# A change to a kernel

A Trainium2 kernel in raw Bass. Each change is traced through the code before it is run; then its result is given, and at the end why.

## The inputs

From the reference program:

~~~python
kernel_name = 'mk_adj_resnorm_d4_adj_r2_622e81'
~~~

The reference program's inputs, by name, type and shape:

~~~text
x: float32 [2048, 256]
adj: float32 [2048, 2048]
L0_gnn_W_stack: float32 [2, 256, 512]
L1_gnn_W: float32 [256, 256]
L2_gnn_W_neigh: float32 [256, 256]
L2_gnn_b_neigh: float32 [256]
L2_gnn_W_self: float32 [256, 256]
L2_gnn_b_self: float32 [256]
L3_gnn_W1: float32 [256, 128]
L3_gnn_b1: float32 [128]
L3_gnn_W2: float32 [128, 256]
L3_gnn_b2: float32 [256]
~~~

## The kernel

This version passes the check below. Parts that the changes do not touch are left out, as marked.

~~~python
from contextlib import ExitStack
import concourse.bass as bass
from concourse import mybir
F32 = mybir.dt.float32
F32R = mybir.dt.float32r
I32 = mybir.dt.int32
BF16 = mybir.dt.bfloat16
ALU = mybir.AluOpType
ACT = mybir.ActivationFunctionType
AX = mybir.AxisListType
P = 128
LN_EPS = 1e-5
DEG_EPS = 1e-5
SLOPE = 0.01
def before(b, u, n=1):
    for _ in range(n):
        b, u = (b, 0) if u else (b - 2, 1)
    return b, u
def inside(b, u, tiles):
    return not isinstance(b, int) or 0 <= b + u < tiles
# ... lines 21 to 24 left out
        self.sem, self.base = sem, base
def ge(eng, signal, count):
    if isinstance(count, int) and count <= 0:
        return
    if isinstance(signal, Signal):
        eng.wait_ge(signal.sem, count + signal.base)
    else:
        eng.wait_ge(signal, count)
def alone(eng, passed):
    eng.sem_inc(passed, 1)
def adjacency_resnet(nc, x, adj, w_gat, w_gcn, w_neigh, b_neigh, w_self, b_self, w1, b1, w2, b2, out):
    N, D = x.shape
    NT = N // P
    KT = D // P
    CH = 512
    NCH = N // CH
    TPC = CH // P
# ... lines 42 to 44 left out
    QUARTERS = 4
    PIECES = [(q * TPC, (q + 1) * TPC) for q in range(NCH - 1)] + [(NT - TPC, NT - 2), (NT - 2, NT)]
    HID = w1.shape[1]
# ... lines 48 to 57 left out
    ctx = ExitStack()
    with ctx:
        def sem(name):
            return ctx.enter_context(nc.semaphore(name))
# ... lines 62 to 69 stand in the diff
        w3bl = sb("w3bl", [P, D], F32R)
        ident = sb("ident", [P, P])
        identr = sb("identr", [P, P], F32R)
# ... lines 73 to 76 left out
        zb = [sb(f"zb{u}", [P, D]) for u in range(2)]
# ... lines 78 to 85 left out
        mv = sb("mv", [P, NT, 2])
        sd = sb("sd", [P, NT])
        rstd = sb("rstd", [P, NT])
# ... lines 89 to 107 left out
        bout = sb("bout", [P, D])
# ... lines 109 to 135 left out
        gat.close()
        pm = sb("pm", [P, NT, 2 * D], F32R)
        quick = ExitStack()
        at16 = [sb(f"at16_{r}", [P, NT, P], BF16, quick) for r in range(RING)]
        adjr = sb("adjr", [P, NT, N], F32R, quick)
        quick.close()
# ... lines 142 to 147 stand in the diff
        nat_all = sb("nat", [P, NCH, CH], F32, turned)
        nat = [nat_all[:, c, :] for c in range(NCH)]
        turned.close()
        gring = [sb(f"general_stationary{u}", [P, N], F32R, slow) for u in range(2)]
        gringh = [gring[0][:, c * CH:(c + 1) * CH] for c in range(NCH)]
        gringl = [gring[1][:, c * CH:(c + 1) * CH] for c in range(NCH)]
        slow.close()
        scores = ctx.enter_context(nc.psum_tensor("scores", [P, N], F32))
        tb = [ctx.enter_context(nc.psum_tensor(f"tb{i}", [P, CH], F32)) for i in range(2)]
        ob0 = ctx.enter_context(nc.psum_tensor("ob0", [P, CH], F32))
        xb0 = ctx.enter_context(nc.psum_tensor("xb0", [P, CH], F32))
        ob = [ob0, scores[:, 0:CH]]
        xb = [xb0, scores[:, CH:2 * CH]]
# ... lines 161 to 166 stand in the diff
        s_cst = sem("constants_ready")
        s_x = [sem(f"features_loaded_{g}") for g in range(NCH)]
        s_wraw = sem("weights_loaded")
# ... lines 170 to 191 left out
                def s(name, total):
                    return counter(f"gat_{name}", total)
# ... lines 194 to 251 left out
        class Agg:
            def __init__(self, name, width, proj, norm, load_self, last):
                def s(what, total):
                    return counter(f"agg_{what}", total)
# ... lines 256 to 265 left out
                self.mm = s("sums_done", 4 * NT)
# ... lines 267 to 269 left out
                self.y = s("residual_added", NT * norm)
                self.stat = s("statistics", NT * norm)
                self.mv = s("mean_variance", NT * norm)
# ... lines 273 to 279 stand in the diff
                self.prj = s("projection_done", NT * bool(proj))
                self.pk = s("projection_kept", NT * bool(proj))
                self.rt = s("self_term_ready", NT * c)
                self.rout = s("self_term_stored", 16 * NT * c)
                self.ph = sem(f"agg_moving_hi_{name}")
                self.pl = sem(f"agg_moving_lo_{name}")
                self.done = sem(f"agg_tile_sums_done_{name}")
        C = Agg("block1", D, (w2h, w2l, KT, 2 * D), True, False, False)
        Dg = Agg("block2", D, (w3ah, w3al, KT, HID), True, True, False)
        E = Agg("block3a", HID, None, False, False, False)
        F = Agg("block3b", HID, (w3bh, w3bl, 1, D), True, False, True)
        aggs = [C, Dg, E, F]
        s_bt = sem("block3_biases_loaded")
        s_last = sem("block1_last_tile_chunks_done")
        s_self = sem("self_loops_ready")
# ... lines 295 to 300 stand in the diff
            bank = xb[t % 2] if isinstance(t, int) and t >= NT - 4 else xb0
            return bank[:, 0:D], bank[:, D:2 * D]
        def middle(eng, slot):
            with eng.Fori(2, NT // 2 - 1) as half:
                slot(2 * half, 0)
                slot(2 * half, 1)
# ... lines 307 to 312 left out
        def _(sp):
            per_k = "(k p) n -> p k n"
            for g in range(NCH):
                sp.dma_start(keep[:, g * TPC:(g + 1) * TPC, :], x_all[:, g * TPC:(g + 1) * TPC, :]).then_inc(s_x[g], 16)
# ... lines 317 to 402 left out
            def stages(quick):
                for k, a in enumerate(aggs):
# ... lines 405 to 407 left out
                    if k == 0:
                        sp.wait_ge(n_prj, NT)
                        sp.dma_start(bout[:, :], b2[None, :].to_broadcast([P, D])).then_inc(s_bt, 16)
                        sp.dma_start(bhid[:, :], b1[None, :].to_broadcast([P, HID])).then_inc(s_bt, 16)
                    def load_res(b, u):
# ... lines 413 to 426 stand in the diff
                    def store_self(b, u):
                        t = b + u
# ... lines 429 to 435 stand in the diff
                    def slot(b, u, fin=True):
                        if a.last:
                            if inside(*before(b, u, 4), NT):
                                store(*before(b, u, 4))
                            load_res(b, u)
                            return
                        if fin:
                            store(*before(b, u, 2))
                        load_res(b, u)
                        if quick and a is C and b + u + 2 * RING < NT:
                            turn_halves(b + u + 2 * RING)
                        if fin:
                            store_self(*before(b, u, 2))
# ... lines 449 to 463 left out
                    for u in range(2):
                        if a is C:
                            ge(sp, C.y, NT - 1 + u)
                            ge(sp, C.out[u], 16)
                            sp.dma_start(xres[u][:, :], xs_rows[u]).then_inc(Dg.xres[u].sem, 16)
                            ge(sp, C.rout, 16 * (u + 1))
                            sp.dma_start(rin[u][:, :], rs_rows[u]).then_inc(Dg.rin[u].sem, 16)
# ... lines 471 to 494 left out
        def _(pool):
# ... lines 496 to 503 left out
            def widen(t):
# ... lines 505 to 515 left out
                for q in range(QUARTERS):
                    js = slice(q * NT // QUARTERS, (q + 1) * NT // QUARTERS)
                    nc.gpsimd.tensor_copy(adjr[:, t, js.start * P:js.stop * P],
                                          at16[r][:, js, :].rearrange("p a i -> p (a i)")).then_inc(s_conv, 1)
            for l, g in enumerate(G):
# ... lines 521 to 531 left out
                def mask(b, u):
                    t = b + u
                    ge(pool, g.adj[u], 8 * b + 16)
                    for c in range(NCH):
                        ge(pool, g.ex, 4 * t + c + 1)
                        cs = slice(c * CH, (c + 1) * CH)
                        nc.gpsimd.tensor_tensor(prob[u][:, cs], prob[u][:, cs], arow[u][:, cs],
                                                ALU.mult).then_inc(g.msk.sem, 1)
                def residual(b, u):
# ... lines 541 to 543 left out
                    nc.gpsimd.tensor_tensor(zb[u][:, :], zb[u][:, :], keep[:, t, :], ALU.add).then_inc(g.zx.sem, 1)
                def keep_rows(b, u):
                    if l < LAYERS - 1:
                        ge(pool, g.new, b + u + 1)
                        alone(pool, passed["gpsimd"])
                        nc.gpsimd.tensor_copy(keep[:, b + u, :], xs[u][:, :]).then_inc(g.rows.sem, 1)
                def slot(b, u, main=True, nxt=True, av=True, fin=True):
                    if fin:
                        keep_rows(*before(b, u, 2))
                    if nxt:
                        query(*after(b, u))
                    if main:
                        mask(b, u)
                    if av:
                        residual(*before(b, u))
# ... lines 559 to 574 left out
            def term(a, b, u):
                t = b + u
                if a is not F:
                    ge(pool, a.r, t + 1)
                if a is Dg:
                    ge(pool, a.rin[u], 8 * b + 16)
                    nc.gpsimd.tensor_tensor(zb[u][:, :], zb[u][:, :], rin[u][:, :], ALU.add).then_inc(a.rb.sem, 1)
                elif a is E:
                    nc.gpsimd.tensor_tensor(zb[u][:, 0:HID], zb[u][:, 0:HID], bhid[:, :], ALU.add).then_inc(a.rb.sem, 1)
# ... lines 584 to 596 stand in the diff
                ge(pool, s_loop, t - 1)
# ... lines 598 to 604 stand in the diff
                    if t:
# ... lines 606 to 612 stand in the diff
                general()
            with pool.Else():
                exact()
        @block.scalar
        def _(act):
            def copy(dst, src, **kw):
                return nc.scalar.activation(dst, src, ACT.Copy, **kw)
            def features(i):
                for k in range(KT):
                    act.wait_ge(s_x0t, KT * i + k + 1)
                    copy(xtall_h[:, k, i * CH:(i + 1) * CH], tb[k][:, :]).then_inc(s_x0h, 1)
            def weights():
                act.wait_ge(s_wraw, 5 * 16)
                copy(w1h[:, :, :], w1_raw).then_inc(s_wh, 1)
                copy(w3ah[:, :, :], w3a_raw).then_inc(s_wh, 1)
                copy(w3bh[:, :], w3b_raw).then_inc(s_wh, 1)
                for k in range(KT):
                    act.wait_ge(s_w2t, k + 1)
                    copy(w2h[:, k, :], tb[k][:, :]).then_inc(s_w2h, 1)
            features(0)
            act.wait_ge(s_wgraw[0], 16)
            copy(wg_h[:, :, :], wg_raw).then_inc(s_wgh[0], 1)
            features(1)
            def n_deviation(t):
                ge(act, G[-1].mv, t + 1)
                nc.scalar.activation(sd[:, bass.ds(t, 1)], mv[:, t, 1:2], ACT.Sqrt, bias=eps[:, :]).then_inc(s_sd0, 1)
            def n_hi(t, u):
                act.wait_ge(n_xtr, t + 1)
                ge(act, n_prj, t - 1)
                copy(xt_h[u][:, :, :], n_banks(t)[0].rearrange("p (k i) -> p k i", k=KT)).then_inc(n_xth, 1)
            def n_moving(t, u):
# ... lines 644 to 646 left out
                copy(pm[:, t, 0:D], n_banks(t)[1], scale=dinv[:, bass.ds(t, 1)]).then_inc(n_ph, 1)
            def layer(l, g, previous):
                def weight_hi(n):
                    act.wait_ge(s_wgraw[n], 16)
                    ge(act, g.prod, 4 * NCH + 1)
                    copy(wg_h[:, :, :], wg_raw).then_inc(s_wgh[n], 1)
                act.sem_inc(g.kept.sem, 1)
                def group(i):
                    ge(act, g.kept, i + 1)
                    for o in range(KT):
                        ge(act, g.prod, 4 * i + o + 2)
                        copy(wht_g[:, o, :], scores[:, o * CH:(o + 1) * CH]).then_inc(g.staged.sem, 1)
# ... lines 659 to 714 left out
                def cast_halves(b, u):
                    if l == 0:
# ... lines 717 to 720 left out
                        for h in range(2):
                            hs = slice(h * N // 2, (h + 1) * N // 2)
# ... lines 723 to 785 left out
            _, hi, lo_half = last_layer
            def keep_adj(t, c):
# ... lines 788 to 790 left out
                copy(adjt[:, t, c * CH:(c + 1) * CH], tb[c % 2][:, :]).then_inc(C.kept.sem, 1)
# ... lines 792 to 804 left out
            def parts(k, a, quick):
                w, prev = a.w, aggs[k - 1] if k else None
                def bank(b, u):
                    return sums[(b + u) % BANKS] if quick else ob[u]
                def split(q):
                    js = slice(*PIECES[q])
                    if quick and a is F:
                        act.wait_ge(Dg.done, NT)
                    elif quick and q < NCH - 1:
                        act.wait_ge(s_last, q + 1)
                    elif quick:
                        act.wait_ge(C.done, NT)
# ... lines 817 to 823 stand in the diff
                        kt = a.proj[2]
                        ge(act, a.xtr, t + 1)
                        ge(act, a.prj, t - 1)
                        copy(xt_h[u][:, 0:kt, :], xb[u][:, 0:kt * P].rearrange("p (k i) -> p k i", k=kt))\
                            .then_inc(a.xth.sem, 1)
                def lo_half(b, u):
                    t = b + u
                    if quick:
                        act.wait_ge(a.done, t + 1)
# ... lines 833 to 841 left out
                    copy(tmp[:, 0:w], bank(b, u)[:, w:2 * w], **kw).then_inc(a.tmp.sem, 1)
                def deviation(b, u):
                    t = b + u
                    if a.norm:
                        ge(act, a.mv, t + 1)
                        nc.scalar.activation(sd[:, u:u + 1], mv[:, u, 1:2], ACT.Sqrt, bias=eps[:, :])\
                            .then_inc(a.sd.sem, 1)
                def keep_proj(b, u):
                    t = b + u
                    if a.proj and not a.last:
                        width = min(D, a.proj[3])
                        ge(act, a.prj, t + 1)
                        alone(act, passed["scalar"])
                        if quick and a is Dg:
                            act.wait_ge(s_conv, QUARTERS * NT)
                            copy(pme[:, t, 0:HID], jb[u][:, 0:HID]).then_inc(a.pk.sem, 1)
# ... lines 858 to 863 stand in the diff
                        keep_adj(q, c)
                for k, a in enumerate(aggs):
                    split, rows_hi, lo_half, deviation, keep_proj = parts(k, a, False)
                    def hi(t, c):
# ... lines 868 to 872 left out
                        copy(gringh[c], adjt[:, t, c * CH:(c + 1) * CH]).then_inc(a.ah.sem, 1)
                    def slot(b, u, main=True, nxt=True, ep=True, fin=True):
                        t = b + u
                        p, pp = before(b, u), before(b, u, 2)
                        if fin:
                            rows_hi(*pp)
                        if ep:
                            lo_half(*p)
                        if main:
                            hi(t, 2)
                        if a is not F and ep:
                            deviation(*p)
                        if a is F and inside(*before(b, u, 3), NT):
                            deviation(*before(b, u, 3))
                        if main:
                            hi(t, 3)
                        if fin:
                            keep_proj(*pp)
                        if nxt:
                            hi(t + 1, 0)
                            hi(t + 1, 1)
# ... lines 894 to 909 left out
            def exact():
                for k, a in enumerate(aggs):
                    _, rows_hi, lo_half, deviation, keep_proj = parts(k, a, True)
                    split = parts(k + 1, aggs[k + 1], True)[0] if not a.last else None
                    def slot(b, u, ep=True, fin=True):
                        p, pp = before(b, u), before(b, u, 2)
                        if ep:
# ... lines 917 to 944 stand in the diff
                        split(4)
                    else:
                        lo_half(NT - 2, 0)
# ... lines 948 to 973 left out
        def _(dve):
            dve.wait_ge(s_id, 2)
            nc.vector.tensor_copy(identr[:, :], ident[:, :]).then_inc(s_idr, 1)
            def rest(dst, v, h):
                return nc.vector.tensor_tensor(dst, v, h.bitcast(F32), ALU.subtract)
            def features(i):
                for k in range(KT):
                    dve.wait_ge(s_x0h, KT * i + k + 1)
                    gs = slice(i * CH, (i + 1) * CH)
                    rest(xtall_l[:, k, gs], tb[k][:, :], xtall_h[:, k, gs]).then_inc(s_x0l, 1)
            def weights():
                dve.wait_ge(s_wh, 3)
                rest(w1l[:, :, :], w1_raw, w1h[:, :, :]).then_inc(s_wl, 1)
                rest(w3al[:, :, :], w3a_raw, w3ah[:, :, :]).then_inc(s_wl, 1)
                rest(w3bl[:, :], w3b_raw, w3bh[:, :]).then_inc(s_wl, 1)
                for k in range(KT):
                    dve.wait_ge(s_w2h, k + 1)
                    rest(w2l[:, k, :], tb[k][:, :], w2h[:, k, :]).then_inc(s_w2l, 1)
# ... lines 992 to 1018 left out
            def layer(l, g, previous):
# ... lines 1020 to 1146 left out
                def rows_lo(b, u):
                    if l < LAYERS - 1:
                        t = b + u
                        ge(dve, g.xth, t + 1)
                        cols = bass.ts(t, P)
                        rest(xtall_l[:, :, cols], xb0[:, 0:D].rearrange("p (k i) -> p k i", k=KT),
                             xtall_h[:, :, cols]).then_inc(g.xtl.sem, 1)
                def slot(b, u, main=True, av=True, fin=True, turned=True, last=False):
                    p, pp = before(b, u), before(b, u, 2)
# ... lines 1156 to 1260 left out
            def parts(k, a, quick):
                w, prev = a.w, aggs[k - 1] if k else None
                def bank(b, u):
                    return sums[(b + u) % BANKS] if quick else ob[u]
# ... lines 1265 to 1271 stand in the diff
                        kt = a.proj[2]
                        ge(dve, a.xth, t + 1)
                        ge(dve, a.prj, t - 1)
                        rest(xt_l[u][:, 0:kt, :], xb[u][:, 0:kt * P].rearrange("p (k i) -> p k i", k=kt),
                             xt_h[u][:, 0:kt, :]).then_inc(a.xtl.sem, 1)
                def total(b, u):
# ... lines 1278 to 1281 left out
                    dst, o = zb[u][:, 0:w], bank(b, u)[:, 0:w]
                    if a is F:
                        ge(dve, a.xtr, t - 1)
                        dst = rin[u][:, 0:w]
                    if a in (C, Dg):
                        d = dinv if a is C else rdeg
                        nc.vector.scalar_tensor_tensor(dst, o, d[:, bass.ds(t, 1)], tmp[:, 0:w],
                                                       ALU.mult, ALU.add).then_inc(a.r.sem, 1)
                    else:
                        nc.vector.tensor_tensor(dst, o, tmp[:, 0:w], ALU.add).then_inc(a.r.sem, 1)
                    if quick and a is C:
                        dve.wait_ge(s_self, t + 1)
                        ge(dve, a.r, t + 1)
# ... lines 1295 to 1301 stand in the diff
                        else:
                            last = prev if prev.norm else aggs[k - 2]
                            ge(dve, last.out[u], 8 * NT)
                            ge(dve, last.xtr, NT)
                def residual(b, u):
                    with_residual(b, u)
                    if a.norm:
                        statistics(b, u)
                        mean_variance(b, u)
                def with_residual(b, u):
                    t = b + u
                    if a is C and quick:
# ... lines 1314 to 1323 stand in the diff
                        ge(dve, a.prj, t + 1)
                        ge(dve, a.new, t - 1)
                        nc.vector.tensor_tensor(zb[u][:, :], jb[u][:, 0:D], xres[u][:, :], ALU.add)\
                            .then_inc(a.y.sem, 1)
                    else:
                        ge(dve, a.xres[u], 8 * b + 16)
                        nc.vector.scalar_tensor_tensor(zb[u][:, :], zb[u][:, :], 0.0, xres[u][:, :],
                                                       ALU.max, ALU.add).then_inc(a.y.sem, 1)
                def statistics(b, u):
                    t = b + u
                    ge(dve, a.y, t + 1)
                    nc.vector.bn_stats(stats[u][:, :], zb[u][:, :]).then_inc(a.stat.sem, 1)
                def mean_variance(b, u):
                    t = b + u
                    ge(dve, a.stat, t + 1)
                    ge(dve, a.sd, t - 1)
                    alone(dve, passed["vector"])
                    nc.vector.bn_aggr(mv[:, u, :], stats[u][:, :]).then_inc(a.mv.sem, 1)
                def norm(b, u):
                    if a.norm:
                        inverse(b, u)
                        normed(b, u)
                def inverse(b, u):
                    t = b + u
                    ge(dve, a.sd, t + 1)
                    nc.vector.reciprocal(rstd[:, u:u + 1], sd[:, u:u + 1]).then_inc(a.rstd.sem, 1)
# ... lines 1350 to 1355 stand in the diff
                    ge(dve, a.out[u], 8 * b)
                    nc.vector.tensor_scalar(xs[u][:, :], zb[u][:, :], mv[:, u, 0:1], rstd[:, u:u + 1],
                                            ALU.subtract, ALU.mult).then_inc(a.new.sem, 1)
                def self_term(b, u):
                    t = b + u
                    if a is C:
                        ge(dve, a.prj, t + 1)
# ... lines 1363 to 1366 left out
                def moving_lo(b, u):
                    t = b + u
                    if quick and a is Dg:
                        ge(dve, a.pk, t + 1)
                        dve.wait_ge(s_emov, t)
                        rest(part[:, :], jb[u][:, 0:HID], pme[:, t, 0:HID]).then_inc(s_part, 1)
                        dve.wait_ge(s_part, t + 1)
                        nc.vector.tensor_tensor(pme[:, t, HID:2 * HID], jb[u][:, HID:2 * HID], part[:, :], ALU.add)\
                            .then_inc(s_emov, 1)
                steps = (with_residual, statistics, mean_variance, inverse, normed, moving_lo)
                return split, rows_lo, total, residual, norm, self_term, steps
            def general():
                for k, a in enumerate(aggs):
                    split, rows_lo, total, residual, norm, self_term, _ = parts(k, a, False)
                    def lo(t, c):
# ... lines 1382 to 1384 left out
                        rest(gringl[c], adjt[:, t, c * CH:(c + 1) * CH], gringh[c]).then_inc(a.al.sem, 1)
                    def slot(b, u, main=True, nxt=True, ep=True, fin=True):
                        t = b + u
                        p, pp = before(b, u), before(b, u, 2)
                        if fin:
                            rows_lo(*pp)
                        if ep:
                            total(*p)
                        if main:
                            lo(t, 2)
                        e = before(b, u, 3) if a is F else p
                        ended = inside(*e, NT) if a is F else ep
                        if ended:
                            residual(*e)
                        if main:
                            lo(t, 3)
                        if ended:
                            norm(*e)
                        if fin:
                            self_term(*pp)
                        if nxt:
                            lo(t + 1, 0)
                            lo(t + 1, 1)
# ... lines 1408 to 1418 left out
                    slot(NT - 2, 1, nxt=False)
                    slot(NT, 0, main=False, nxt=False)
# ... lines 1421 to 1426 stand in the diff
                    with_residual, statistics, mean_variance, inverse, normed, moving_lo = steps
                    split = parts(k + 1, aggs[k + 1], True)[0] if not a.last else None
                    def slot(b, u, ep=True, fin=True):
# ... lines 1430 to 1451 stand in the diff
                            if fin:
                                residual(*pp)
                            return
                        if fin:
                            rows_lo(*pp)
                        if ep:
                            residual(*p)
                            norm(*p)
# ... lines 1460 to 1477 stand in the diff
                        residual(NT - 2, 0)
                        split(3)
                        residual(NT - 2, 1)
                        split(4)
                    else:
                        total(NT - 2, 0)
                        rows_lo(NT - 4, 1)
# ... lines 1485 to 1514 left out
        def _(pe):
            def mm(o, l, r, start, stop):
                return nc.tensor.matmul(o, l, r, start=start, stop=stop)
            def exact3(o, pairs):
                terms = [p for sh, sl, mh, ml in pairs for p in ((sh, mh), (sh, ml), (sl, mh))]
# ... lines 1520 to 1558 left out
            def layer(l, g, previous):
# ... lines 1560 to 1625 left out
                def attend(b, u, c):
                    t = b + u
                    ge(pe, g.al, 4 * t + c + 1)
                    bank = attention_bank(b, u)
# ... lines 1630 to 1639 left out
                def rows(b, u):
# ... lines 1641 to 1723 left out
            _, turn, attend = last_layer
# ... lines 1725 to 1745 left out
            def parts(k, a):
# ... lines 1747 to 1756 left out
                def rows(b, u):
                    t = b + u
                    if a.proj:
# ... lines 1760 to 1764 left out
                        for h in range(a.proj[2]):
                            hs = slice(h * P, (h + 1) * P)
# ... lines 1767 to 1785 left out
            def general():
# ... lines 1787 to 1794 left out
                for k, a in enumerate(aggs):
                    begin, rows, project = parts(k, a)
# ... lines 1797 to 1810 left out
                    def slot(b, u, main=True, ep=True, fin=True):
                        for c in range(NCH):
                            if main:
                                main_sum(b, u, c)
                            if c == 1 and fin:
                                project(*before(b, u, 2))
                        if ep:
                            rows(*before(b, u))
# ... lines 1819 to 1827 left out
            def exact():
                def moving_ready(k, j):
                    a = aggs[k]
                    if a is C:
                        pe.wait_ge(n_pl, j + 1)
                    elif a is E:
                        pe.wait_ge(s_emov, j + 1)
                    elif j in [p[0] for p in PIECES]:
                        pe.wait_ge(a.pl, [p[0] for p in PIECES].index(j) + 1)
# ... lines 1837 to 1847 left out
                def sum_over(k, t, first, stop):
                    a = aggs[k]
                    w = a.w
                    moving = pme if a is E else pm
                    for j in range(first, stop):
                        if j == 0:
                            bank_free(k, t)
                            if a is C:
                                pe.wait_ge(s_conv, QUARTERS * (t + 1))
                        if t < BANKS:
                            moving_ready(k, j)
                        done = mm(sums[t % BANKS][:, 0:2 * w], adjr[:, t, j * P:(j + 1) * P], moving[:, j, 0:2 * w],
                                  j == 0, j == NT - 1)
                        if j == NT - 1:
                            done.then_inc(a.done, 1)
                        elif a is C and t == NT - 1 and j % TPC == TPC - 1:
                            done.then_inc(s_last, 1)
                def chunk(k, c, *tiles):
                    for t in tiles:
                        sum_over(k, t, c * TPC, (c + 1) * TPC)
                def end_sums(k, first):
# ... lines 1869 to 1876 stand in the diff
                    if t < 2:
                        ge(pe, C.pk, NT)
                        ge(pe, C.rt, NT)
                    pe.wait_ge(s_emov, t - 1) if t > 1 else None
                    for h in range(KT):
                        mm(jb[u][:, 0:2 * HID], xt_h[u][:, h, :], w3a[:, h, :], h == 0, False)
                        last = mm(jb[u][:, 0:HID], xt_l[u][:, h, :], w3a[:, h, 0:HID], False, h == KT - 1)
                    last.then_inc(Dg.prj.sem, 1)
                def tile(t):
                    return t // 2 * 2, t % 2
                def body(k, rows, project):
                    ended = iter([(step, i) for i in range(NT) for step in (rows, project)])
                    def steps(n):
# ... lines 1890 to 1922 left out
                D_rows(NT - 2, 1)
                chunk(2, 2, 2, 3)
                for t in range(BANKS):
                    sum_over(2, t, NT - 4, NT - 2)
                D_project(NT - 2, 1)
                for t in range(BANKS):
# ... lines 1929 to 1956 stand in the diff
                exact()
            with pe.Else():
                general()
# ... lines 1960 to 1977 left out
~~~

## The check

Each version is built for the chip and then run in the instruction-level simulator with its race detector on. The run must end, and the outputs must be finite and agree with the reference within bounds. A version can fail by a data race, a semaphore race, a deadlock, NaN or inf, wrong values, a read of memory that it has not written, or a refusal by the build. The simulator fills memory that was never written with NaN and refuses most reads of bytes that still belong to an earlier tile. The race detector takes semaphore waits and drains, with what follows from them, as order. Queue order serves between TensorE's matmuls and transposes, except in the row-tile case below; on another engine it does not order a compute instruction's write after an earlier compute instruction's read, whatever the distance. It also counts as data races, when nothing orders them, two engines on one PSUM bank and 32-partition quadrant, reads included; two matmuls from different row tiles of one tiling mode into one bank and quadrant; and two Pool instructions in which different Q7 cores both read or both write the same 16 partitions, the cores being counted from each operand's start partition. A wait on an engine's compute instruction covers its earlier compute instructions. Most reads of SBUF or PSUM bytes last written under another tensor's name are refused, padding included.

## Change 1, to the kernel above

~~~diff
--- before.py
+++ after.py
@@ -62,8 +62,11 @@
         def sb(name, shape, dt=F32, scope=ctx):
             return scope.enter_context(nc.sbuf_tensor(name, shape, dt))
         keep = sb("keep", [P, NT, D])
-        w2h = sb("w2h", [P, KT, 2 * D], F32R)
-        w2l = sb("w2l", [P, KT, 2 * D], F32R)
+        wide = ExitStack()
+        w2h = sb("w2h", [P, KT, 2 * D], F32R, wide)
+        w2l = sb("w2l", [P, KT, 2 * D], F32R, wide)
+        wide.close()
+        hid = sb("hidden_rows", [P, NT, HID])
         w3a = sb("w3a", [P, KT, 2 * HID], F32R)
         w3ah, w3al = w3a[:, :, 0:HID], w3a[:, :, HID:2 * HID]
         w3bh = sb("w3bh", [P, D], F32R)
@@ -142,6 +145,10 @@
         moved = ExitStack()
         pme = sb("pme", [P, NT, 2 * HID], F32R, moved)
         moved.close()
+        across = ExitStack()
+        fsum_h = sb("fsum_h", [P, N], F32R, across)
+        fsum_l = sb("fsum_l", [P, N], F32R, across)
+        across.close()
         slow = ExitStack()
         adjt = sb("adjt", [P, NT, N], F32, slow)
         turned = ExitStack()
@@ -161,6 +168,10 @@
         jb = [scores[:, 2 * CH:3 * CH], scores[:, 3 * CH:4 * CH]]
         sums = [ob[0], ob[1], tb[0], tb[1]]
         BANKS = len(sums)
+        GROUPS = [(0, 4), (4, 8), (8, 12), (12, 14), (14, 16)]
+        fbank = sums + [xb[0]]
+        pbank = jb + [xb[1]]
+        LEAD = [0, 4, 8, 11, 13]
         passed = {e: sem(f"waits_passed_{e}") for e in ("sync", "gpsimd", "scalar", "vector")}
         s_id = sem("identity_ready")
         s_idr = sem("identity_r_ready")
@@ -273,7 +284,7 @@
                 self.sd = s("deviation", NT * norm)
                 self.rstd = s("deviation_inverse", NT * norm)
                 self.new = s("rows_ready", NT)
-                self.out = [s(f"rows_stored_{u}", 8 * NT * norm) for u in range(2)]
+                self.out = [s(f"{'result' if last else 'rows'}_stored_{u}", 8 * NT * norm) for u in range(2)]
                 self.xtr = s("rows_transposed", NT * bool(proj))
                 self.xth = s("rows_hi", NT * bool(proj))
                 self.xtl = s("rows_lo", NT * bool(proj))
@@ -295,6 +306,9 @@
         s_loop = sem("self_loops_added")
         s_part = sem("block3_moving_low_parts")
         s_emov = sem("block3_moving_ready")
+        s_fh = sem("block3_sums_hi")
+        s_fl = sem("block3_sums_lo")
+        s_kb = sem("block3_residual_biased")
         def attention_bank(b, u):
             return jb[1] if isinstance(b, int) and b + u == NT - 1 else ob0
         def n_banks(t):
@@ -413,14 +427,14 @@
                         t = b + u
                         if a is Dg and isinstance(t, int) and t < 2:
                             return
-                        if a.norm:
+                        if a.norm and not (quick and a is F):
                             ge(sp, a.y, t - 1)
                             sp.dma_start(xres[u][:, :], xs_rows[t]).then_inc(a.xres[u].sem, 16)
                         if a.load_self:
                             sp.dma_start(rin[u][:, :], rs_rows[t]).then_inc(a.rin[u].sem, 16)
                     def store(b, u):
                         t = b + u
-                        if a.norm:
+                        if a.norm and not (quick and a is Dg):
                             ge(sp, a.new, t + 1)
                             dst = out_rows if a.last else xs_rows
                             sp.dma_start(dst[t], xs[u][:, :]).then_inc(a.out[u].sem, 16)
@@ -429,7 +443,7 @@
                         if a is C:
                             ge(sp, a.rt, t + 1)
                             sp.dma_start(rs_rows[t], rst[:, :]).then_inc(a.rout.sem, 16)
-                    if k and a.norm:
+                    if k and a.norm and not (quick and a is F):
                         src = aggs[k - 1] if aggs[k - 1].norm else aggs[k - 2]
                         for u in range(2):
                             ge(sp, src.out[u], 8 * NT)
@@ -584,13 +598,20 @@
                 else:
                     ge(pool, a.xres[u], 8 * b + 16)
                     nc.gpsimd.tensor_tensor(xres[u][:, :], xres[u][:, :], bout[:, :], ALU.add).then_inc(a.rb.sem, 1)
-            def terms():
+            def residual_bias(b, u):
+                t = b + u
+                ge(pool, Dg.xtr, t + 1)
+                alone(pool, passed["gpsimd"])
+                nc.gpsimd.tensor_tensor(keep[:, t, :], keep[:, t, :], bout[:, :], ALU.add).then_inc(s_kb, 1)
+            def terms(quick):
                 pool.wait_ge(s_bt, 32)
-                for a in (Dg, E, F):
+                for a in (Dg, E) if quick else (Dg, E, F):
                     with pool.Fori(0, NT // 2) as half:
                         b = 2 * half
-                        term(a, b, 0)
-                        term(a, b, 1)
+                        for u in range(2):
+                            term(a, b, u)
+                            if quick and a is E:
+                                residual_bias(b, u)
             def self_loop(t):
                 pool.wait_ge(n_pl, NT)
                 pool.wait_ge(n_prj, NT)
@@ -598,7 +619,7 @@
                 nc.gpsimd.tensor_tensor(rin[t % 2][:, :], pm[:, t, 0:D].bitcast(F32), pm[:, t, D:2 * D].bitcast(F32),
                                         ALU.add).then_inc(s_self, 1)
             def general():
-                terms()
+                terms(False)
             def exact():
                 for t in range(NT):
                     self_loop(t)
@@ -606,7 +627,7 @@
                         widen_next = t + RING - 1
                         if widen_next < NT:
                             widen(widen_next)
-                terms()
+                terms(True)
             pool.wait_ge(s_flag, 1)
             low = pool.value_load(anylow[0:1, 0:1])
             with pool.If(low > 0):
@@ -817,7 +838,7 @@
                     else:
                         ge(act, prev.mm, 4 * (NT - 1) + min(q + 1, NCH))
                     ge(act, prev.pk if prev.proj else prev.new, js.stop)
-                    copy(pm[:, js, 0:w], keep[:, js, 0:w]).then_inc(a.ph, 1)
+                    copy(pm[:, js, 0:w], (hid if quick and a is F else keep)[:, js, 0:w]).then_inc(a.ph, 1)
                 def rows_hi(b, u):
                     t = b + u
                     if a.proj:
@@ -858,6 +879,10 @@
                         else:
                             copy(keep[:, t, 0:width], jb[u][:, 0:width]).then_inc(a.pk.sem, 1)
                 return split, rows_hi, lo_half, deviation, keep_proj
+            def sums_hi(q):
+                first, stop = GROUPS[q]
+                act.wait_ge(F.done, q + 1)
+                copy(fsum_h[:, first * P:stop * P], fbank[q][:, 0:(stop - first) * P]).then_inc(s_fh, 1)
             def general():
                 with act.Fori(0, NT) as q:
                     for c in range(NCH):
@@ -917,28 +942,25 @@
                             lo_half(*p)
                         if a is E and u and b % TPC == 0:
                             split(b // TPC - 1)
-                        if a is F and inside(*before(b, u, 4), NT):
-                            deviation(*before(b, u, 4))
                         if fin:
                             rows_hi(*pp)
-                        if a is not F and ep:
+                        if ep:
                             deviation(*p)
                         if fin:
                             keep_proj(*pp)
+                    if a is F:
+                        for t in range(NT):
+                            if t in LEAD:
+                                sums_hi(LEAD.index(t))
+                            deviation(t // 2 * 2, t % 2)
+                        continue
                     lo_half(0, 0)
-                    if a is not F:
-                        deviation(0, 0)
+                    deviation(0, 0)
                     slot(2, 0)
                     slot(2, 1)
                     unrolled(slot)
                     slot(NT - 2, 0)
-                    if a.last:
-                        slot(NT - 2, 1)
-                        slot(NT, 0)
-                        slot(NT, 1, ep=False)
-                        slot(NT + 2, 0, ep=False, fin=False)
-                        slot(NT + 2, 1, ep=False, fin=False)
-                    elif a is E:
+                    if a is E:
                         lo_half(NT - 2, 0)
                         lo_half(NT - 2, 1)
                         split(3)
@@ -1265,7 +1287,8 @@
                 def split(q):
                     js = slice(*PIECES[q])
                     ge(dve, a.ph, q + 1)
-                    rest(pm[:, js, w:2 * w], keep[:, js, 0:w], pm[:, js, 0:w]).then_inc(a.pl, 1)
+                    rest(pm[:, js, w:2 * w], (hid if quick and a is F else keep)[:, js, 0:w], pm[:, js, 0:w])\
+                        .then_inc(a.pl, 1)
                 def rows_lo(b, u):
                     t = b + u
                     if a.proj:
@@ -1295,7 +1318,11 @@
                         nc.vector.scalar_tensor_tensor(zb[u][:, :], rin[u][:, :], dinv[:, bass.ds(t, 1)], zb[u][:, :],
                                                        ALU.mult, ALU.add).then_inc(s_loop, 1)
                 def rows_free(b, u):
-                    if isinstance(b, int) and b == 0:
+                    if quick and a is F:
+                        if b == 0:
+                            ge(dve, C.out[u], 8 * NT)
+                            ge(dve, C.xtr, NT)
+                    elif isinstance(b, int) and b == 0:
                         if not k:
                             dve.wait_ge(n_xtr, NT)
                             dve.wait_ge(n_out[u], 16 * NT // 2)
@@ -1314,10 +1341,18 @@
                         dve.wait_ge(s_loop, t + 1)
                     elif a is C:
                         ge(dve, a.r, t + 1)
+                    elif quick and a is F:
+                        dve.wait_ge(s_kb, t + 1)
+                        ge(dve, a.prj, t + 1)
+                        ge(dve, a.new, t - 1)
+                        nc.vector.tensor_tensor(zb[u][:, :], pbank[t % 3][:, 0:D], keep[:, t, :], ALU.add)\
+                            .then_inc(a.y.sem, 1)
+                        return
                     else:
                         ge(dve, a.rb, t + 1)
                     if not a.norm:
-                        nc.vector.tensor_scalar(keep[:, t, 0:w], zb[u][:, 0:w], 0.0, None, ALU.max)\
+                        dst = hid if quick else keep
+                        nc.vector.tensor_scalar(dst[:, t, 0:w], zb[u][:, 0:w], 0.0, None, ALU.max)\
                             .then_inc(a.new.sem, 1)
                         return
                     if a.last:
@@ -1350,6 +1385,11 @@
                 def normed(b, u):
                     t = b + u
                     ge(dve, a.rstd, t + 1)
+                    if quick and a is Dg:
+                        dve.wait_ge(a.pl, len(PIECES))
+                        nc.vector.tensor_scalar(keep[:, t, :], zb[u][:, :], mv[:, u, 0:1], rstd[:, u:u + 1],
+                                                ALU.subtract, ALU.mult).then_inc(a.new.sem, 1)
+                        return
                     rows_free(b, u)
                     if a.proj and not a.last:
                         ge(dve, a.xtr, t - 1)
@@ -1421,6 +1461,11 @@
                     slot(NT, 1, main=False, nxt=False, ep=False)
                     if a is F:
                         slot(NT + 2, 0, main=False, nxt=False, ep=False, fin=False)
+            def sums_lo(q):
+                first, stop = GROUPS[q]
+                dve.wait_ge(s_fh, q + 1)
+                rest(fsum_l[:, first * P:stop * P], fbank[q][:, 0:(stop - first) * P],
+                     fsum_h[:, first * P:stop * P]).then_inc(s_fl, 1)
             def exact():
                 for k, a in enumerate(aggs):
                     _, rows_lo, total, residual, norm, self_term, steps = parts(k, a, True)
@@ -1430,22 +1475,6 @@
                         p, pp = before(b, u), before(b, u, 2)
                         if ep:
                             total(*p)
-                        if a is F:
-                            y, z = before(b, u, 3), before(b, u, 4)
-                            summed, ended = inside(*y, NT), inside(*z, NT)
-                            if fin:
-                                rows_lo(*pp)
-                            if summed:
-                                with_residual(*y)
-                            if ended:
-                                inverse(*z)
-                            if summed:
-                                statistics(*y)
-                            if ended:
-                                normed(*z)
-                            if summed:
-                                mean_variance(*y)
-                            return
                         if a is E:
                             if not u and b % TPC == 2 and b > 2:
                                 split(b // TPC - 1)
@@ -1460,18 +1489,28 @@
                         if fin:
                             self_term(*pp)
                             moving_lo(*pp)
+                    if a is F:
+                        for t in range(NT + 1):
+                            y, z = (t // 2 * 2, t % 2), ((t - 1) // 2 * 2, (t - 1) % 2)
+                            if t in LEAD:
+                                sums_lo(LEAD.index(t))
+                            if t < NT:
+                                with_residual(*y)
+                            if t:
+                                inverse(*z)
+                            if t < NT:
+                                statistics(*y)
+                            if t:
+                                normed(*z)
+                            if t < NT:
+                                mean_variance(*y)
+                        continue
                     slot(0, 1, fin=False)
                     slot(2, 0)
                     slot(2, 1)
                     unrolled(slot)
                     slot(NT - 2, 0)
-                    if a.last:
-                        slot(NT - 2, 1)
-                        slot(NT, 0)
-                        slot(NT, 1, ep=False)
-                        slot(NT + 2, 0, ep=False, fin=False)
-                        slot(NT + 2, 1, ep=False, fin=False)
-                    elif a is E:
+                    if a is E:
                         total(NT - 2, 0)
                         residual(NT - 4, 1)
                         total(NT - 2, 1)
@@ -1869,8 +1908,44 @@
                     for t in range(BANKS):
                         sum_over(k, t, first, NT)
                 C_rows, C_project = parts(0, C)[1:]
-                D_rows, _ = parts(1, Dg)[1:]
-                F_rows, F_project = parts(3, F)[1:]
+                def D_rows(b, u):
+                    t = b + u
+                    ge(pe, Dg.new, t + 1)
+                    if t < 2:
+                        ge(pe, C.xtl, NT)
+                    ge(pe, Dg.xtl, t - 1)
+                    for h in range(KT):
+                        hs = slice(h * P, (h + 1) * P)
+                        last = nc.tensor.transpose(xb[u][:, hs], keep[:, t, hs], ident[:, :])
+                    last.then_inc(Dg.xtr.sem, 1)
+                def across_sums(q, first, stop):
+                    t0, t1 = GROUPS[q]
+                    for j in range(first, stop):
+                        if j == 0 and q < BANKS:
+                            ge(pe, E.r, NT - BANKS + 1 + q)
+                        elif j == 0:
+                            ge(pe, Dg.xtl, NT)
+                        if q == 0:
+                            moving_ready(3, j)
+                        for half in range(2):
+                            done = mm(fbank[q][:, 0:(t1 - t0) * P], pm[:, j, half * HID:(half + 1) * HID],
+                                      adjr[:, t0:t1, j * P:(j + 1) * P], j == 0 and not half,
+                                      j == NT - 1 and half == 1)
+                        if j == NT - 1:
+                            done.then_inc(F.done, 1)
+                def F_project(t):
+                    q = [q for q, (t0, t1) in enumerate(GROUPS) if t0 <= t < t1][0]
+                    ts = slice(t * P, (t + 1) * P)
+                    bank = pbank[t % 3][:, 0:D]
+                    pe.wait_ge(s_fh, q + 1)
+                    if t < 3:
+                        ge(pe, Dg.xtl, NT)
+                        pe.wait_ge(s_emov, NT)
+                    ge(pe, F.y, t - 2)
+                    mm(bank, fsum_h[:, ts], w3bh[:, :], True, False)
+                    mm(bank, fsum_h[:, ts], w3bl[:, :], False, False)
+                    pe.wait_ge(s_fl, q + 1)
+                    mm(bank, fsum_l[:, ts], w3bh[:, :], False, True).then_inc(F.prj.sem, 1)
                 def D_project(b, u):
                     t = b + u
                     ge(pe, Dg.xtl, t + 1)
@@ -1929,28 +2004,15 @@
                     sum_over(2, t, NT - 2, NT - 1)
                 end_sums(2, NT - 1)
                 body(2, None, None)
-                for c in range(NCH - 1):
-                    chunk(3, c, 0, 1, 2, 3)
-                for t in range(BANKS):
-                    sum_over(3, t, NT - 4, NT - 2)
-                end_sums(3, NT - 2)
-                for t in range(BANKS, NT):
-                    first = t - BANKS if t < BANKS + 2 else t - 2
-                    if t == BANKS + 1:
-                        first = 2
-                    for c in range(NCH):
-                        if c == 0:
-                            F_rows(*tile(first))
-                        chunk(3, c, t)
-                        if c == 1:
-                            F_project(*tile(first))
-                        if t < BANKS + 2 and c == 2:
-                            F_rows(*tile(first + 1))
-                        if t < BANKS + 2 and c == 3:
-                            F_project(*tile(first + 1))
-                for u in range(2):
-                    F_rows(NT - 2, u)
-                    F_project(NT - 2, u)
+                across_sums(0, 0, NT)
+                for q, steps in ((1, {3: 0, 6: 1, 9: 2, 12: 3}), (2, {3: 4, 6: 5, 9: 6, 12: 7}),
+                                 (3, {5: 8, 9: 9, 13: 10}), (4, {2: 11, 8: 12, 13: 13})):
+                    for j in range(NT):
+                        across_sums(q, j, j + 1)
+                        if j in steps:
+                            F_project(steps[j])
+                F_project(NT - 2)
+                F_project(NT - 1)
             pe.wait_ge(s_flag, 1)
             low = pe.value_load(anylow[0:1, 0:1])
             with pe.If(low < 1):
~~~

### Trace

1. Hunks in order.
- Scopes: `w2h`, `w2l` go into `wide`, closed at once; `hid` takes their bytes.
- `fsum_h`, `fsum_l` in scope `across`, after `moved` closes.
- `GROUPS`, `fbank` (ob0, scores bank 0, tb0, tb1, xb0), `pbank` (scores banks 2, 3, 1), `LEAD`.
- The last block's `out` counter is renamed `result_stored`; new `s_fh`, `s_fl`, `s_kb`.
- SP: exact path drops F's `xres` loads and Dg's stores.
- Pool: `terms(quick)` drops F and adds `residual_bias` on `keep`.
- ACT: F's split reads `hid`; `sums_hi`; F loop replaced.
- DVE: split, `rows_free`, F residual, E into `hid`, Dg rows into `keep`, `sums_lo`, F loop.
- PE: `D_rows` from `keep`, `across_sums`, new `F_project`, new F schedule.

2. Sizes. `bank[:, D:2 * D]` in a 512-column bank fits D = 256, so KT = 2. F projects with kt = 1 and `w3bh` is `[P, D]`, so HID = 128. N = 2048 follows from five groups up to 16 tiles. `w2h` + `w2l` = 2 × 2×512×4 = 8192 bytes; `hid` = 16×128×4 = 8192 bytes. Nothing after it moves. `fsum_h` + `fsum_l` = 2 × 8192 bytes, equal to `pme` (16×256×4 = 16384), at the same base. No growth.

3. Can `hid` overwrite `w2h` too early? E's `tensor_scalar(dst[:, t, 0:w], ...)` follows E's total, which follows `a.done` of E. PE issued the block 1 projection before those sums, and a wait on a PE instruction covers earlier ones. F's split waits `prev.new, js.stop` before ACT reads `hid[:, js, 0:w]`, and DVE waits `a.ph`. All bytes read carry the name `hid`. General code still uses `keep`.

4. Can `fsum_*` overwrite live bytes? `sums_hi(q)` waits `F.done, q + 1`; PE finished the E sums, the last readers of `pme`, before that. `pme`'s writers were awaited by PE through `s_emov`. Is `adjr`, still read by PE, under `fsum`? `fsum` covers exactly `pme`'s bytes, and `pme` was already live while `adjr` was read in E's sums, so the range ends before `adjr`. Each `fsum_h` group is written once.

5. Counters. `ge` adds `signal.base`, so a skipped increment could leave a later block's count short. Dg no longer increments `out`, whose only later user is F, now under `result_stored`. Skipped F increments (`xres`, `rb`, `tmp`, `r`, `xtr`, `xth`, `xtl`) have no later block. `prj`, `y`, `stat`, `mv`, `sd`, `rstd`, `new` still get NT from each block that declares them: Dg's new branch increments `a.new`. `C.out[u]` reaches 8 × 16 = 128 = `8 * NT`. Definitions of `counter` are left out.

6. `keep` as Dg's row store. Old readers are Dg's splits: ACT into `pm`, then DVE. `dve.wait_ge(a.pl, len(PIECES))` waits for 5, and split(4) comes after `prev.pk` NT, so ACT's writes to `keep` are covered as well. Those splits are issued in the preceding block's trip, so DVE does not wait on itself. PE reads after `Dg.new, t + 1`. Pool modifies tile t after `Dg.xtr, t + 1`, after the transpose. DVE reads after `s_kb, t + 1`. E no longer writes `keep`, as `dst = hid`. Pool's dynamic index has `alone` before it as in `keep_rows`; input and output start on the same partition, so each core keeps its own partitions.

7. `across_sums` arithmetic. Formerly out[i, w] = Σ adjr[p, t, jP+i]·pm[p, j, w]. Now the stationary is `pm[:, j, half*HID:...]` (128 columns) and moving is `adjr[:, t0:t1, j*P:(j+1)*P]`, giving out[w, (t,i)], with hi and lo halves accumulated. Width is 4×128 = 512 or 2×128 = 256, within a bank, as the Trainium skill's PSUM page requires. Start is only at j = 0, half 0. The moving operand is three-dimensional against a flat output with equal element counts; dim 0 is still the partition dim. The Trainium skill does not say whether the builder wants equal shapes, so some refusal risk stays.

8. PSUM freedom. q = 0..3 wait `E.r` 13, 14, 15, 16: the totals of tiles 12..15, the last in ob0, scores 0, tb0, tb1. E's total adds `tmp`, the ACT copy from the same bank. q = 4 waits `Dg.xtl` NT for xb0. `pbank`: t < 3 waits `Dg.xtl` NT for xb[1] and `s_emov` NT for `jb` (after `pk`, ACT's reading). Later, `F.y, t - 2`: at t = 3 count 1, meaning tile 0 was read. `fbank[1]` is scores bank 0 and `pbank[2]` bank 1, so they do not collide. ACT and DVE read one fbank in turn, via `s_fh`.

9. Interleaved accumulation: `F_project` runs between j steps of group q. Could its start clear the open sum? The PSUM page limits the clearing to one bank, and the banks differ.

10. F on DVE, same-engine writes. `ge(dve, a.new, t - 1)` is skipped for t = 0, 1, while E read `zb` at tiles 14, 15. The wait on `F.prj` closes it: it leads back through `s_fh`, `F.done`, `F.pl` 5, `F.ph` 5, to `E.new` NT. For t = 7, `a.new` 6 covers normed(5), last reader of zb[1]. `mv[u]`: mean_variance(t) waits stat(t), issued after normed(t-2). `rstd[u]`: inverse(t-1) waits sd(t-1), hence mv(t-1), issued after normed(t-3). `sd[u]`: ACT waits mv(t), issued after inverse(t-2). `xs[u]`: `C.out`, `C.xtr` at b = 0, then `8 * b` with F's own stores: b = 2 gives 16, one store of that parity.

11. Does the schedule cycle? PE: group 0, then in group 1 projections 0–3 after j = 3, 6, 9, 12. They need `s_fh` 1, `s_fl` 1, and for tile 3 `F.y` 1. ACT does sums_hi(0), deviations 0–3, then sums_hi(1); deviation 3 needs projection 3, which PE issues before group 1 ends. Group 2: projection 4 needs `s_fh` 2; available. Group 3: projections 8, 9, 10 need `s_fh` 3, issued at t = 8 after deviation 7; projection 7 is issued. At t = 11 ACT and DVE want F.done 4; group 3 ends after projection 10. Group 4: projection 11 (group 2), then 12, 13 need `s_fh` 4, from t = 11 before deviation 11. At t = 13 both want `F.done` 5; group 4 ends after projection 13, needing only `F.y` 11. Then 14 and 15 need `F.y` 12 and 13, both before DVE's t = 13 block. No cycle.

12. DVE's order: at t = 13 `sums_lo(4)` waits `s_fh` 5; ACT reaches it after deviation 12, whose mean_variance(12) was issued at t = 12. The final trip t = 16 only does inverse(15) and normed(15). SP stores follow `F.new`.

13. Values of the projection: hi·hi, hi·lo, lo·hi with `w3bh`, `w3bl`; output is nodes × 256; `keep + bout` plays the former `xres + bout`. Neither E nor F scales by degree. `tensor_tensor` has one PSUM operand, as the PSUM page demands. The transposes read fp32 `keep` with fp32 `ident`.

14. Weighing. No fault is established. The remaining doubts are the three-dimensional moving operand and the unseen total of semaphores (five more). The riskiest new access is Dg's write into `keep`, closed by `dve.wait_ge(a.pl, len(PIECES))`, with Pool's in-place add closed by `ge(pool, Dg.xtr, t + 1)`. A pass is forecast.

Verdict before the run: it passes the check (chance of passing: 80 in 100).

### Result

The version passed the check.

## Why change 1 passed

A near version deadlocked:

~~~text
DeadlockException: Deadlock detected!
simulate(): machine quiescent with 18 timeline(s) still parked — deadlock:
  core 0 I-11589: parked on SemWait { wait: SyncWait { sync_type: semaphore, id: 240, ant_name: Some("block3_sums_hi"), wait_mode: sem_ge_imm, wait_value: Some(2), wait_reg: None }, receive_overhead_ns: 12 }
  core 0 I-13510: parked on SemWait { wait: SyncWait { sync_type: semaphore, id: 96, ant_name: Some("barrier_Pool_Activation_PE_DVE_SP_gather"), wait_mode: sem_ge_imm, wait_value: Some(4), wait_reg: None }, receive_overhead_ns: 8 }
[cut]
~~~

From that version to this one:

~~~diff
--- before.py
+++ after.py
@@ -285,5 +285,5 @@
                 self.rstd = s("deviation_inverse", NT * norm)
                 self.new = s("rows_ready", NT)
-                self.out = [s(f"rows_stored_{u}", 8 * NT * norm) for u in range(2)]
+                self.out = [s(f"{'result' if last else 'rows'}_stored_{u}", 8 * NT * norm) for u in range(2)]
                 self.xtr = s("rows_transposed", NT * bool(proj))
                 self.xth = s("rows_hi", NT * bool(proj))
~~~

The change could most easily have broken at the store counters. `ge` waits for `count + signal.base`, and the blocks' `out` counters were reserved in turn under one name, `8 * NT * norm`: 128 for each block with `norm`, 0 for `block3a`. On the exact path block 2 no longer stores, because of `if a.norm and not (quick and a is Dg)`. Under the shared name F would start at base 256 while only C's 128 increments had come. The line that keeps it right is `s(f"{'result' if last else 'rows'}_stored_{u}", ...)`: F counts on its own name.

The near version shows the failure. In F's trip t = 3, `normed` of tile 2 meets `ge(dve, a.out[u], 8 * b)` with b = 2: 256 + 16 = 272. C's 128 plus one F store, 16, gives 144 at most. `mean_variance` of tile 3 stands behind it on DVE, so ACT stays in `deviation` of tile 3 and never reaches `sums_hi(1)`. The message shows a wait on `block3_sums_hi` for 2. It does not name the engine; likely this is PE in `F_project(4)`, since DVE stops earlier.

The rule comes from the code: a wait above a base needs every increment reserved below it. `counter` itself is left out; the near run supports this reading.

On a chip. No chip run of this version is shown, and a pass in the simulator leaves that open.

The trace in hindsight. Step 5 decided it: `ge` adds `signal.base`, and Dg's skipped stores do not count against F, "now under `result_stored`". Step 10 recounts the wait itself: b = 2 gives 16, one store of that parity.

One step is false. Step 11 says projection 13 is "needing only `F.y` 11"; the code also waits `s_fh` 4, which the same step names for 12 and 13, and `s_fl` 4. Both come from t = 11, so no cycle follows.

Step 5 rested on the left-out `counter`, and said so. Step 4's equal base for `fsum_h` and `pme` is inferred from the scopes. The pass settles for the build and simulator step 14's doubts, the three-dimensional moving operand and the semaphore total.

To carry over. When one path stops incrementing a semaphore that successive blocks share through reserved bases, check every later block's base against the increments that path really makes, or give the later block its own semaphore.
